# A change to a kernel

A Trainium2 kernel in Tile for eight cores. Each change is traced through the code before it is run; then its result is given, and at the end why.

## The inputs

From the reference program:

~~~python
kernel_name = 'mk_macaron_d2_jaxref_r8_f5cf4f'
~~~

The reference program's inputs, by name, type and shape, before any split over the cores:

~~~text
L0_attn_x: bfloat16 [16, 256, 128]
L0_attn_Wqa: bfloat16 [128, 64]
L0_attn_Wqb: bfloat16 [64, 128]
L0_attn_Wkva: bfloat16 [128, 32]
L0_attn_Wkvb: bfloat16 [32, 64]
L0_attn_Wout: bfloat16 [128, 128]
L0_attn_bout: bfloat16 [128]
L0_ffn_w_gate: bfloat16 [352, 128]
L0_ffn_w_up: bfloat16 [352, 128]
L0_ffn_w_down: bfloat16 [128, 352]
L1_attn_Wqkv: bfloat16 [128, 384]
L1_attn_bqkv: bfloat16 [384]
L1_attn_Wout: bfloat16 [128, 128]
L1_attn_bout: bfloat16 [128]
L1_ffn_router_w: bfloat16 [8, 128]
L1_ffn_w_gate: bfloat16 [8, 128, 512]
L1_ffn_w_up: bfloat16 [8, 128, 512]
L1_ffn_w_down: bfloat16 [8, 512, 128]
~~~

## The kernel

This version passes the check below.

~~~python
import numpy as np
from concourse import mybir
import concourse.bass as bass
F32 = mybir.dt.float32
F32R = mybir.dt.float32r
F16 = mybir.dt.float16
BF16 = mybir.dt.bfloat16
I16 = mybir.dt.int16
OP = mybir.AluOpType
ACT = mybir.ActivationFunctionType
AX = mybir.AxisListType
def input_shard_spec():
    return {"L0_attn_x": (("core_a", "core_b", "hbm"), None, None)}
def _host_consts():
    d = 8
    inv_freq = (1.0 / 10000.0 ** (np.arange(0, d, 2, dtype=np.float32) / d)).astype(np.float32)
    t = np.arange(256, dtype=np.float32)
    fr = np.outer(t, inv_freq).astype(np.float32)
    cos, sin = np.cos(fr), np.sin(fr)
    tab = np.zeros((128, 2, 16), np.float32)
    for tt in range(2):
        c, s = cos[tt * 128:(tt + 1) * 128], sin[tt * 128:(tt + 1) * 128]
        tab[:, tt, 0:8:2] = c
        tab[:, tt, 1:8:2] = c
        tab[:, tt, 8:16:2] = -s
        tab[:, tt, 9:16:2] = s
    return tab.reshape(128, 32)
def kernel(tc, ins, outs):
    nc = tc.nc
    import ml_dtypes
    V, S, G, T = nc.vector, nc.scalar, nc.gpsimd, nc.tensor
    ident_d = nc.inline_tensor(np.eye(128, dtype=np.float32).astype(ml_dtypes.bfloat16), name="ident_c")
    identf_d = nc.inline_tensor(np.eye(128, dtype=np.float32), name="identf_c")
    identh_d = nc.inline_tensor(np.eye(128, dtype=np.float16), name="identh_c")
    rope_d = nc.inline_tensor(_host_consts(), name="rope_c")
    sel = np.zeros((8, 8, 128), np.float32)
    for e in range(8):
        sel[e, e, :] = 1.0
    sel_d = nc.inline_tensor(sel.reshape(8, 1024).astype(ml_dtypes.bfloat16), name="sel_c")
    kk, qq = np.meshgrid(np.arange(128), np.arange(128), indexing="xy")
    NEG = -30000.0
    msk = np.zeros((128, 2, 128), np.float32)
    msk[:, 0, :] = np.where(kk > qq, NEG, 0.0)
    msk[:, 1, :] = np.where(kk < qq, NEG, 0.0)
    msk_d = nc.inline_tensor(msk.reshape(128, 256), name="mask_c")
    import contextlib
    st = contextlib.ExitStack()
    with st:
        cp = st.enter_context(tc.sbuf_pool(name="const", bufs=1))
        wk = st.enter_context(tc.sbuf_pool(name="work", bufs=1))
        ps = st.enter_context(tc.psum_pool(name="psum", bufs=2))
        def sb(shape, dt, name):
            return cp.tile(shape, dt, name=name)
        x_bf = sb([128, 4, 128], BF16, "x_bf")
        nc.sync.dma_start(out=x_bf[:], in_=ins["L0_attn_x"].rearrange("b (t p) e -> p (b t) e", p=128))
        wgu_n = sb([88, 8, 128], BF16, "wgu_n")
        nc.scalar.dma_start(out=wgu_n[:, 0:4, :], in_=ins["L0_ffn_w_gate"].rearrange("(c p) h -> p c h", p=88))
        nc.scalar.dma_start(out=wgu_n[:, 4:8, :], in_=ins["L0_ffn_w_up"].rearrange("(c p) h -> p c h", p=88))
        wd_n = sb([128, 352], BF16, "wd_n")
        nc.sync.dma_start(out=wd_n[:], in_=ins["L0_ffn_w_down"][:, :])
        ident = sb([128, 128], BF16, "ident")
        nc.sync.dma_start(out=ident[:], in_=ident_d[:, :])
        identh = sb([128, 128], F16, "identh")
        nc.sync.dma_start(out=identh[:], in_=identh_d[:, :])
        identf = sb([128, 128], F32, "identf")
        nc.sync.dma_start(out=identf[:], in_=identf_d[:, :])
        rope = sb([128, 2, 16], F32, "rope")
        nc.sync.dma_start(out=rope[:], in_=rope_d[:, :].rearrange("p (t c) -> p t c", t=2))
        wqa = sb([128, 64], BF16, "wqa")
        nc.sync.dma_start(out=wqa[:], in_=ins["L0_attn_Wqa"][:, :])
        wqb = sb([64, 128], BF16, "wqb")
        nc.sync.dma_start(out=wqb[:], in_=ins["L0_attn_Wqb"][:, :])
        wkva = sb([128, 32], BF16, "wkva")
        nc.sync.dma_start(out=wkva[:], in_=ins["L0_attn_Wkva"][:, :])
        wkvb = sb([32, 64], BF16, "wkvb")
        nc.sync.dma_start(out=wkvb[:], in_=ins["L0_attn_Wkvb"][:, :])
        wo0 = sb([128, 128], BF16, "wo0")
        nc.sync.dma_start(out=wo0[:], in_=ins["L0_attn_Wout"][:, :])
        bo0 = sb([1, 128], BF16, "bo0")
        nc.sync.dma_start(out=bo0[:], in_=ins["L0_attn_bout"][None, :])
        wqkv1 = sb([128, 384], BF16, "wqkv1")
        nc.sync.dma_start(out=wqkv1[:], in_=ins["L1_attn_Wqkv"][:, :])
        bq1 = sb([1, 384], BF16, "bq1")
        nc.sync.dma_start(out=bq1[:], in_=ins["L1_attn_bqkv"][None, :])
        wo1 = sb([128, 128], BF16, "wo1")
        nc.sync.dma_start(out=wo1[:], in_=ins["L1_attn_Wout"][:, :])
        bo1 = sb([1, 128], BF16, "bo1")
        nc.sync.dma_start(out=bo1[:], in_=ins["L1_attn_bout"][None, :])
        rw = sb([8, 128], BF16, "rw")
        nc.sync.dma_start(out=rw[:], in_=ins["L1_ffn_router_w"][:, :])
        selt = sb([8, 8, 128], BF16, "selt")
        nc.sync.dma_start(out=selt[:], in_=sel_d[:, :].rearrange("k (e m) -> k e m", e=8))
        maskt = sb([128, 2, 128], F32, "maskt")
        nc.sync.dma_start(out=maskt[:], in_=msk_d[:, :].rearrange("p (t c) -> p t c", t=2))
        mwg = sb([128, 8, 512], BF16, "mwg")
        mwu = sb([128, 8, 512], BF16, "mwu")
        mwd = sb([128, 8, 4, 128], BF16, "mwd")
        for h in range(2):
            es = slice(4 * h, 4 * h + 4)
            nc.sync.dma_start(out=mwg[:, es, :], in_=ins["L1_ffn_w_gate"][es].rearrange("e k f -> k e f"))
            nc.sync.dma_start(out=mwu[:, es, :], in_=ins["L1_ffn_w_up"][es].rearrange("e k f -> k e f"))
            nc.sync.dma_start(out=mwd[:, es], in_=ins["L1_ffn_w_down"][es].rearrange("e (c p) d -> p e c d", p=128))
        ones = sb([128, 512], BF16, "ones")
        V.memset(ones[:], 1.0)
        nhalf = sb([128, 4], F32, "nhalf")
        V.memset(nhalf[:], -0.5)
        zrow = sb([1, 512], BF16, "zrow")
        V.memset(zrow[:], 0.0)
        def bc(ap, n):
            return ap.unsqueeze(len(ap.shape)).to_broadcast(list(ap.shape) + [n])
        def quant(src, dst, P, nb, tag, floor=1e-12, bufs=1):
            amax = wk.tile([128, nb], F32, name="q_amax", tag=tag + "a", bufs=bufs)[:P]
            V.tensor_reduce(out=amax, in_=src, axis=AX.X, op=OP.max, apply_absolute_value=True)
            V.tensor_scalar(out=amax, in0=amax, scalar1=1.0 / 6.0, scalar2=floor, op0=OP.mult, op1=OP.max)
            inv = wk.tile([128, nb], F32, name="q_inv", tag=tag + "i", bufs=bufs)[:P]
            V.tensor_scalar(out=inv, in0=amax, scalar1=1.0 + 2.0 ** -16, scalar2=None, op0=OP.mult)
            V.reciprocal(out=inv, in_=inv)
            xn = wk.tile([128, nb, 16], F32, name="q_xn", tag={"wq1": "P0", "wq2": "P1"}.get(tag, tag + "x"), bufs=bufs)[:P]
            V.tensor_tensor(out=xn, in0=src, in1=bc(inv, 16), op=OP.mult)
            m = wk.tile([128, nb, 16], BF16, name="q_m", tag=tag + "m", bufs=bufs)[:P]
            V.tensor_scalar(out=m.bitcast(I16), in0=xn.bitcast(I16)[:, :, 1::2], scalar1=0x7F80, scalar2=None, op0=OP.bitwise_and)
            V.tensor_scalar(out=m, in0=m, scalar1=1.0, scalar2=96.0, op0=OP.max, op1=OP.mult)
            t = wk.tile([128, nb, 16], BF16, name="q_t", tag=tag + "t", bufs=bufs)[:P]
            V.tensor_tensor(out=t, in0=xn, in1=m, op=OP.add)
            V.tensor_tensor(out=t, in0=t, in1=m, op=OP.subtract)
            V.tensor_tensor(out=dst, in0=t, in1=bc(amax, 16), op=OP.mult)
        wgu_q = sb([88, 8, 128], F32, "wgu_q")
        quant(wgu_n[:].rearrange("p c (b k) -> p (c b) k", k=16), wgu_q[:].rearrange("p c (b k) -> p (c b) k", k=16), 88, 64, "wq1", bufs=1)
        wd_q = sb([128, 352], BF16, "wd_q")
        quant(wd_n[:].rearrange("p (b k) -> p b k", k=16), wd_q[:].rearrange("p (b k) -> p b k", k=16), 128, 22, "wq2", bufs=1)
        wguT = sb([128, 2, 352], F32R, "wguT")
        for c in range(8):
            pt = ps.tile([128, 88], F32, name="pt", tag="big", bufs=3)
            T.transpose(pt[:], wgu_q[:, c, :], identf[:88, :88])
            S.copy(out=wguT[:, c // 4, (c % 4) * 88:(c % 4) * 88 + 88], in_=pt[:])
        wdT = sb([128, 3, 128], BF16, "wdT")
        CH = [(0, 128), (128, 128), (256, 96)]
        for c, (o, n) in enumerate(CH):
            pt = ps.tile([128, 128], BF16, name="pt", tag="big", bufs=3)
            T.transpose(pt[:n, :], wd_q[:, o:o + n], ident[:])
            S.copy(out=wdT[:n, c, :], in_=pt[:n, :])
        w0 = sb([128, 192], F32R, "w0")
        pt = ps.tile([128, 128], BF16, name="pt", tag="big", bufs=3)
        T.transpose(pt[:64, :], wqa[:], ident[:])
        wqaT = sb([64, 128], BF16, "wqaT")
        S.copy(out=wqaT[:], in_=pt[:64, :])
        pt = ps.tile([128, 128], BF16, name="pt", tag="big", bufs=3)
        T.transpose(pt[:32, :], wkva[:], ident[:])
        wkvaT = sb([32, 128], BF16, "wkvaT")
        S.copy(out=wkvaT[:], in_=pt[:32, :])
        pw = ps.tile([128, 512], F32, name="pw", tag="acc")
        T.matmul(pw[:, 0:128], wqaT[:], wqb[:], start=True, stop=True)
        S.copy(out=w0[:, 0:128], in_=pw[:, 0:128])
        pw = ps.tile([128, 512], F32, name="pw", tag="acc")
        T.matmul(pw[:, 0:64], wkvaT[:], wkvb[:], start=True, stop=True)
        S.copy(out=w0[:, 128:192].rearrange("p (c f) -> p f c", c=2), in_=pw[:, 0:64].rearrange("p (f c) -> p f c", c=2))
        wqk1 = sb([128, 2, 4, 4, 32], BF16, "wqk1")
        G.memset(wqk1[:], 0.0)
        bqk1 = sb([1, 2, 4, 4, 32], BF16, "bqk1")
        G.memset(bqk1[:], 0.0)
        for c in range(2):
            G.tensor_copy(out=wqk1[:, c, :, :, 0:8], in_=wqkv1[:, c * 128:(c + 1) * 128].rearrange("p (i j d) -> p i j d", i=4, j=4))
            G.tensor_copy(out=bqk1[:, c, :, :, 0:8], in_=bq1[:, c * 128:(c + 1) * 128].rearrange("p (i j d) -> p i j d", i=4, j=4))
        pb = ps.tile([128, 512], F32, name="pb", tag="acc")
        for c in range(2):
            for i in range(4):
                T.matmul(pb[:, c * 4 + i:c * 4 + i + 1], bqk1[:, c, i].rearrange("p j d -> p (j d)"), ones[0:1, 0:1], start=True, stop=True)
        bcol = sb([128, 8], F32, "bcol")
        V.tensor_copy(out=bcol[:], in_=pb[:, 0:8])
        pbv = ps.tile([128, 512], F32, name="pbv", tag="acc")
        T.matmul(pbv[:, 0:128], bq1[:, 256:384], ones[0:1, 0:128], start=True, stop=True)
        bvb = sb([128, 128], BF16, "bvb")
        V.tensor_copy(out=bvb[:], in_=pbv[:, 0:128])
        bout = sb([128, 2, 128], F32, "bout")
        pbo = ps.tile([128, 512], F32, name="pbo", tag="acc")
        T.matmul(pbo[:, 0:128], ones[0:1, 0:128], bo0[:], start=True, stop=True)
        V.tensor_copy(out=bout[:, 0, :], in_=pbo[:, 0:128])
        pbo = ps.tile([128, 512], F32, name="pbo", tag="acc")
        T.matmul(pbo[:, 0:128], ones[0:1, 0:128], bo1[:], start=True, stop=False)
        T.matmul(pbo[:, 0:128], bvb[:], wo1[:], start=False, stop=True)
        V.tensor_copy(out=bout[:, 1, :], in_=pbo[:, 0:128])
        pt = ps.tile([128, 128], BF16, name="pt", tag="big", bufs=3)
        T.transpose(pt[:, 0:8], rw[:], ident[:8, :8])
        rwT = sb([128, 8], BF16, "rwT")
        S.copy(out=rwT[:], in_=pt[:, 0:8])
        qpad = [sb([128, 2, 5, 4, 32], F16, f"qpad{b}") for b in range(2)]
        vaug0 = [sb([128, 2, 4, 9], F16, f"vaug0{b}") for b in range(2)]
        vaug1 = [sb([128, 2, 16, 9], F16, f"vaug1{b}") for b in range(2)]
        for b in range(2):
            G.memset(qpad[b][:], 0.0)
            G.memset(vaug0[b][:], 1.0)
            G.memset(vaug1[b][:], 1.0)
        lall = sb([128, 4, 32], F32, "lall")
        def wt(shape, dt, name, b, bufs=1):
            return wk.tile(shape, dt, name=name, tag=f"{name}{b}", bufs=bufs)
        def big(shape, dt, name):
            return ps.tile(shape, dt, name=name, tag="big", bufs=3)
        def acc(shape, dt, name):
            return ps.tile(shape, dt, name=name, tag="acc", bufs=2)
        def lnorm(xin, b, dt):
            stt = wt([128, 2, 6], F32, "ln_st", b)
            mv = wt([128, 2, 2], F32, "ln_mv", b)
            for i in range(2):
                V.bn_stats(out=stt[:, i, :], in_=xin[:, i, :])
            for i in range(2):
                V.bn_aggr(out=mv[:, i, :], in_=stt[:, i, :])
            rs = wt([128, 2], F32, "ln_rs", b)
            V.tensor_scalar(out=rs[:], in0=mv[:, :, 1], scalar1=1e-5, scalar2=None, op0=OP.add)
            G.tensor_tensor(out=rs[:], in0=rs[:], in1=nhalf[:, 0:2], op=OP.pow)
            xn = wt([128, 2, 128], dt, "ln_xn" + ("f" if dt == F32 else "b"), b)
            for i in range(2):
                V.tensor_scalar(out=xn[:, i, :], in0=xin[:, i, :], scalar1=mv[:, i, 0:1], scalar2=rs[:, i:i + 1], op0=OP.subtract, op1=OP.mult)
            return xn
        def transp(src, b, f32):
            pt = big([128, 256], F32 if f32 else BF16, "ptx")
            for i in range(2):
                T.transpose(pt[:, i * 128:(i + 1) * 128], src[:, i, :], identf[:] if f32 else ident[:])
            o = wt([128, 256], F32R if f32 else BF16, "xT" + ("f" if f32 else "b"), b)
            S.copy(out=o[:], in_=pt[:])
            return o
        def ffn(b, xin, xout):
            xn = lnorm(xin, b, F32)
            yield
            xq = wt([128, 2, 128], F32, "xq", b)
            quant(xn[:].rearrange("p n (b k) -> p (n b) k", k=16), xq[:].rearrange("p n (b k) -> p (n b) k", k=16), 128, 16, f"qx{b}")
            yield
            xqT = transp(xq, b, True)
            h = wt([128, 2, 352], F32, "ffn_h", b)
            for i in range(2):
                gu = big([128, 2, 512], F32, "gu")
                for c in range(2):
                    T.matmul(gu[:, c, 0:352], xqT[:, i * 128:(i + 1) * 128], wguT[:, c, :], start=True, stop=True)
                th = wt([128, 352], F32, "ffn_t", b, 2)
                S.activation(out=th[:], in_=gu[:, 0, 0:352], func=ACT.Tanh, scale=0.5)
                V.scalar_tensor_tensor(out=h[:, i, :], in0=th[:], scalar=1.0, in1=gu[:, 0, 0:352], op0=OP.add, op1=OP.mult)
                V.tensor_tensor(out=h[:, i, :], in0=h[:, i, :], in1=gu[:, 1, 0:352], op=OP.mult)
                yield
            hq = wt([128, 2, 352], BF16, "ffn_hq", b)
            hqT = wt([128, 2, 3, 128], BF16, "ffn_hqT", b)
            for i in range(2):
                quant(h[:, i].rearrange("p (b k) -> p b k", k=16), hq[:, i].rearrange("p (b k) -> p b k", k=16), 128, 22, f"qh{b}{i}", floor=2e-12)
                pt = big([128, 512], BF16, "pth")
                for c, (o, n) in enumerate(CH):
                    T.transpose(pt[:n, c * 128:(c + 1) * 128], hq[:, i, o:o + n], ident[:])
                S.copy(out=hqT[:, i, 0:2, :], in_=pt[:, 0:256].rearrange("p (c t) -> p c t", c=2))
                S.copy(out=hqT[:96, i, 2, :], in_=pt[:96, 256:384])
                y = acc([128, 128], F32, "ffn_y")
                for c, (o, n) in enumerate(CH):
                    T.matmul(y[:], hqT[:n, i, c, :], wdT[:n, c, :], start=(c == 0), stop=(c == 2))
                V.scalar_tensor_tensor(out=xout[:, i, :], in0=y[:], scalar=0.25, in1=xin[:, i, :], op0=OP.mult, op1=OP.add)
                yield
        def row_max(scores_for):
            mT = wk.tile([128, 4, 256], BF16, name="mT", tag="mT")
            for qb in range(2):
                mpad = wk.tile([128, 4, 4, 32], BF16, name="mpad", tag="mpad")
                V.memset(mpad[:], 0.0)
                mx = wk.tile([128, 4, 4], F32, name="mx", tag="mx")
                for i in range(4):
                    for j in range(4):
                        srow = wk.tile([128, 256], F32, name="srow", tag="srow", bufs=2)
                        nk = scores_for(qb, i, j, srow)
                        V.reduce_max(out=mx[:, i, j:j + 1], in_=srow[:, 0:nk], axis=AX.X)
                V.tensor_scalar(out=mpad[:, :, :, 0], in0=mx[:], scalar1=-1.0, scalar2=None, op0=OP.mult)
                pt = big([128, 512], BF16, "ptm")
                for i in range(4):
                    T.transpose(pt[:, i * 128:(i + 1) * 128], mpad[:, i].rearrange("p j d -> p (j d)"), ident[:])
                S.copy(out=mT[:, :, qb * 128:(qb + 1) * 128], in_=pt[:].rearrange("p (i q) -> p i q", i=4))
            return mT
        def out_proj(av, xb, xout, wo, b, slot):
            l = lall[:, slot, :]
            V.tensor_copy(out=l.rearrange("p (t h) -> p t h", t=2), in_=av[:, :, :, 8])
            r = wt([128, 32], F32, "rl", b)
            V.reciprocal(out=r[:], in_=l)
            O = wt([128, 2, 128], F16, "O", b)
            V.tensor_tensor(out=O[:].rearrange("p t (h d) -> p t h d", d=8), in0=av[:, :, :, 0:8], in1=bc(r[:].rearrange("p (t h) -> p t h", t=2), 8), op=OP.mult)
            pt = big([128, 256], F16, "pto")
            for t in range(2):
                T.transpose(pt[:, t * 128:(t + 1) * 128], O[:, t, :], identh[:])
            OT = wt([128, 256], F16, "OT", b)
            S.copy(out=OT[:], in_=pt[:])
            y = acc([128, 2, 128], F32, "yo")
            for t in range(2):
                T.matmul(y[:, t, :], OT[:, t * 128:(t + 1) * 128], wo[:], start=True, stop=True)
            V.tensor_tensor(out=xout, in0=y[:], in1=xb[:], op=OP.add)
        def attn0(b, xin, xout, safe):
            xn = lnorm(xin, b, F32)
            yield
            xnT = transp(xn, b, True)
            xb = wt([128, 2, 128], F32, "xb", b)
            G.tensor_tensor(out=xb[:], in0=xin, in1=bout[:, 0:1, :].to_broadcast([128, 2, 128]), op=OP.add)
            pq = acc([128, 2, 256], F32, "pq")
            for t in range(2):
                T.matmul(pq[:, t, 0:192], xnT[:, t * 128:(t + 1) * 128], w0[:], start=True, stop=True)
            yield
            r1 = wt([128, 2, 20, 8], F32, "rope1", b)
            r2 = wt([128, 2, 20, 8], F32, "rope2", b)
            qk = pq[:, :, 0:160].rearrange("p t (h d) -> p t h d", d=8)
            V.tensor_tensor(out=r1[:], in0=qk, in1=rope[:, :, 0:8].unsqueeze(2).to_broadcast([128, 2, 20, 8]), op=OP.mult)
            V.tensor_tensor(out=r2[:, :, :, 0:8:2], in0=qk[:, :, :, 1:8:2], in1=rope[:, :, 8:16:2].unsqueeze(2).to_broadcast([128, 2, 20, 4]), op=OP.mult)
            V.tensor_tensor(out=r2[:, :, :, 1:8:2], in0=qk[:, :, :, 0:8:2], in1=rope[:, :, 9:16:2].unsqueeze(2).to_broadcast([128, 2, 20, 4]), op=OP.mult)
            S.copy(out=vaug0[b][:, :, :, 0:8], in_=pq[:, :, 160:192].rearrange("p t (j d) -> p t j d", d=8))
            V.tensor_tensor(out=qpad[b][:, :, 4, :, 0:8], in0=r1[:, :, 16:20, :], in1=r2[:, :, 16:20, :], op=OP.add)
            QT = wt([128, 5, 256], F16, "QT0", b)
            for t in range(2):
                V.tensor_tensor(out=qpad[b][:, t, 0:4, :, 0:8].rearrange("p i j d -> p j i d"),
                                in0=r1[:, t, 0:16, :].rearrange("p (j i) d -> p j i d", j=4),
                                in1=r2[:, t, 0:16, :].rearrange("p (j i) d -> p j i d", j=4), op=OP.add)
                pt = big([128, 640], F16, "ptq")
                for i in range(5):
                    T.transpose(pt[:, i * 128:(i + 1) * 128], qpad[b][:, t, i].rearrange("p j d -> p (j d)"), identh[:])
                S.copy(out=QT[:, :, t * 128:(t + 1) * 128], in_=pt[:].rearrange("p (i q) -> p i q", i=5))
                yield
            sc = 8 ** -0.5
            mT = None
            if safe:
                def scores_for(qb, i, j, srow):
                    pS = big([128, 512], F32, "pS")
                    nk = 128 * (qb + 1)
                    T.matmul(pS[:, 0:nk], QT[32 * j:32 * j + 8, i, qb * 128:(qb + 1) * 128], QT[32 * j:32 * j + 8, 4, 0:nk], start=True, stop=True)
                    if qb:
                        V.tensor_copy(out=srow[:, 0:128], in_=pS[:, 0:128])
                    V.tensor_tensor(out=srow[:, qb * 128:qb * 128 + 128], in0=pS[:, qb * 128:qb * 128 + 128], in1=maskt[:, 0, :], op=OP.add)
                    return nk
                mT = row_max(scores_for)
            Pall = wt([128, 4, 4, 4, 128], BF16, "P", b)
            blocks = ((0, 0), (0, 1), (1, 1))
            for bi, (kb, qb) in enumerate(blocks):
                P = Pall[:, bi]
                for jj in range(2):
                    pS = big([128, 2, 512], F32, "sc0")
                    for j2 in range(2):
                        j = jj * 2 + j2
                        T.matmul(pS[:, j2, :], QT[32 * j:32 * j + 8, 4, kb * 128:(kb + 1) * 128], QT[32 * j:32 * j + 8, 0:4, qb * 128:(qb + 1) * 128], start=True, stop=not safe)
                        if safe:
                            T.matmul(pS[:, j2, :], ones[32 * j:32 * j + 1, 0:128], mT[32 * j:32 * j + 1, :, qb * 128:(qb + 1) * 128], start=False, stop=True)
                    S.activation(out=P[:, jj * 2:jj * 2 + 2].rearrange("p j i q -> p j (i q)"), in_=pS[:], func=ACT.Exp, scale=sc)
                    if kb == qb:
                        pp = P[:, jj * 2:jj * 2 + 2].rearrange("p j i q -> p (j i) q")
                        G.affine_select(out=pp, in_=pp, pattern=[[0, 8], [1, 128]], compare_op=OP.is_ge, fill=0.0, base=0, channel_multiplier=-1)
                    yield
            av = acc([128, 2, 16, 16], F32, "av")
            for j in range(4):
                for i in range(4):
                    h = 4 * j + i
                    T.matmul(av[:, 0, h, 0:9], Pall[:, 0, j, i, :], vaug0[b][:, 0, j, :], start=True, stop=True)
                    T.matmul(av[:, 1, h, 0:9], Pall[:, 1, j, i, :], vaug0[b][:, 0, j, :], start=True, stop=False)
                    T.matmul(av[:, 1, h, 0:9], Pall[:, 2, j, i, :], vaug0[b][:, 1, j, :], start=False, stop=True)
                yield
            out_proj(av, xb, xout, wo0, b, b)
            yield
        def attn1(b, xin, xout, safe):
            xn = lnorm(xin, b, BF16)
            yield
            xnT = transp(xn, b, False)
            xb = wt([128, 2, 128], F32, "xb", b)
            G.tensor_tensor(out=xb[:], in0=xin, in1=bout[:, 1:2, :].to_broadcast([128, 2, 128]), op=OP.add)
            QK = wt([128, 2, 4, 256], F16, "QK1", b)
            for c in (1, 0):
                pq = big([128, 4, 256], F32, "pq1")
                for i in range(4):
                    T.matmul(pq[:, i, :], wqk1[:, c, i].rearrange("p j d -> p (j d)"), xnT[:], start=True, stop=False)
                    T.matmul(pq[:, i, :], bqk1[:, c, i].rearrange("p j d -> p (j d)"), ones[0:1, 0:256], start=False, stop=True)
                (S.copy if c else V.tensor_copy)(out=QK[:, c], in_=pq[:])
            pv = acc([128, 2, 128], F32, "pv1")
            for t in range(2):
                T.matmul(pv[:, t, :], xnT[:, t * 128:(t + 1) * 128], wqkv1[:, 256:384], start=True, stop=True)
            V.tensor_copy(out=vaug1[b][:, :, :, 0:8], in_=pv[:].rearrange("p t (h d) -> p t h d", d=8))
            yield
            sc = float(np.float32(1.0 / np.sqrt(128)))
            mT = None
            if safe:
                def scores_for(qb, i, j, srow):
                    pS = big([128, 512], F32, "pS")
                    T.matmul(pS[:, 0:256], QK[32 * j:32 * j + 8, 0, i, qb * 128:(qb + 1) * 128], QK[32 * j:32 * j + 8, 1, i, :], start=True, stop=True)
                    V.tensor_copy(out=srow[:, qb * 128:qb * 128 + 128], in_=pS[:, qb * 128:qb * 128 + 128])
                    o = 128 * (1 - qb)
                    V.tensor_tensor(out=srow[:, o:o + 128], in0=pS[:, o:o + 128], in1=maskt[:, qb, :], op=OP.add)
                    return 256
                mT = row_max(scores_for)
            Pall = wt([128, 2, 4, 4, 256], BF16, "P", b)
            for i0 in range(0, 4, 2):
                for kb in range(2):
                    for jj in range(2):
                        pS = big([128, 2, 2, 256], F32, "sc1")
                        for di in range(2):
                            i = i0 + di
                            for j2 in range(2):
                                j = jj * 2 + j2
                                T.matmul(pS[:, j2, di, :], QK[32 * j:32 * j + 8, 1, i, kb * 128:(kb + 1) * 128], QK[32 * j:32 * j + 8, 0, i, :], start=True, stop=not safe)
                                if safe:
                                    T.matmul(pS[:, j2, di, :], ones[32 * j:32 * j + 1, 0:128], mT[32 * j:32 * j + 1, i, :], start=False, stop=True)
                        S.activation(out=Pall[:, kb, i0:i0 + 2, jj * 2:jj * 2 + 2, :].rearrange("p i j q -> p j i q"), in_=pS[:], func=ACT.Exp, scale=sc)
                        yield
                    ob = 1 - kb
                    pp = Pall[:, kb, i0:i0 + 2, :, ob * 128:(ob + 1) * 128].rearrange("p i j q -> p (i j) q")
                    sgn = 1 if kb == 0 else -1
                    G.affine_select(out=pp, in_=pp, pattern=[[0, 8], [-sgn, 128]], compare_op=OP.is_ge, fill=0.0, base=0, channel_multiplier=sgn)
            av = acc([128, 2, 16, 16], F32, "av")
            for h in range(16):
                i, j = h // 4, h % 4
                for qb in range(2):
                    for kb in range(2):
                        T.matmul(av[:, qb, h, 0:9], Pall[:, kb, i, j, qb * 128:(qb + 1) * 128], vaug1[b][:, kb, h, :], start=(kb == 0), stop=(kb == 1))
                if h % 4 == 3:
                    yield
            out_proj(av, xb, xout, wo1, b, 2 + b)
            yield
        def moe(b, xin, xout):
            xn = lnorm(xin, b, BF16)
            yield
            xnT = transp(xn, b, False)
            lg = big([128, 2, 8], F32, "lg")
            for i in range(2):
                T.matmul(lg[:, i, :], xnT[:, i * 128:(i + 1) * 128], rwT[:], start=True, stop=True)
            l = wt([128, 2, 8], F32, "l", b)
            V.tensor_copy(out=l[:], in_=lg[:])
            top = wt([128, 2, 8], F32, "top", b)
            for i in range(2):
                V.max(out=top[:, i, :], in_=l[:, i, :])
            sm = wt([128, 2], F32, "sm", b)
            V.tensor_tensor(out=sm[:], in0=top[:, :, 0], in1=top[:, :, 1], op=OP.add)
            d = wt([128, 2, 8], F32, "d", b)
            V.scalar_tensor_tensor(out=d[:], in0=l[:], scalar=2.0, in1=bc(sm[:], 8), op0=OP.mult, op1=OP.subtract)
            th = wt([128, 2, 8], F32, "th", b)
            S.activation(out=th[:], in_=d[:], func=ACT.Tanh, scale=0.5)
            mk = wt([128, 2, 8], F32, "mk", b)
            V.tensor_tensor(out=mk[:], in0=l[:], in1=top[:, :, 1:2].to_broadcast([128, 2, 8]), op=OP.is_ge)
            cw = wt([128, 2, 8], BF16, "cw", b)
            V.scalar_tensor_tensor(out=cw[:], in0=th[:], scalar=1.0, in1=mk[:], op0=OP.add, op1=OP.mult)
            pc = big([128, 256], BF16, "pc")
            for i in range(2):
                T.transpose(pc[:8, i * 128:(i + 1) * 128], cw[:, i, :], ident[:])
            cwT = wt([8, 256], BF16, "cwT", b)
            V.tensor_copy(out=cwT[:], in_=pc[:8, :])
            yield
            y = acc([128, 256], F32, "moe_y")
            T.matmul(y[:], zrow[:, 0:128], zrow[:, 0:256], start=True, stop=False, skip_group_check=True)
            xs = wt([128, 8, 256], BF16, "xs", b)
            for e in range(8):
                if e % 4 == 0:
                    pcb = big([128, 4, 256], F32, "pcb")
                    for k in range(4):
                        T.matmul(pcb[:, k, :], selt[:, e + k, :], cwT[:], start=True, stop=True)
                    V.tensor_tensor(out=xs[:, e:e + 4, :], in0=pcb[:], in1=xnT[:].unsqueeze(1).to_broadcast([128, 4, 256]), op=OP.mult)
                for c2 in range(2):
                    gu = big([128, 2, 2, 256], F32, "gum")
                    for c in range(2):
                        cc = (c2 * 2 + c) * 128
                        T.matmul(gu[:, 0, c, :], mwg[:, e, cc:cc + 128], xnT[:], start=True, stop=True)
                    for c in range(2):
                        cc = (c2 * 2 + c) * 128
                        T.matmul(gu[:, 1, c, :], mwu[:, e, cc:cc + 128], xs[:, e, :], start=True, stop=True)
                    sl = wt([128, 2, 256], BF16, "sl", b, 3)
                    S.activation(out=sl[:], in_=gu[:, 0], func=ACT.Silu)
                    h = wt([128, 2, 256], BF16, "hm", b, 3)
                    V.tensor_tensor(out=h[:], in0=sl[:], in1=gu[:, 1], op=OP.mult)
                    for c in range(2):
                        for i in range(2):
                            T.matmul(y[:, i * 128:(i + 1) * 128], h[:, c, i * 128:(i + 1) * 128], mwd[:, e, c2 * 2 + c, :], start=False, stop=(e == 7 and c2 == 1 and c == 1), skip_group_check=True)
                    yield
            V.scalar_tensor_tensor(out=xout, in0=y[:].rearrange("p (n d) -> p n d", n=2), scalar=0.25, in1=xin, op0=OP.mult, op1=OP.add)
            yield
        def run(*gens):
            live = [(g if isinstance(g, tuple) else (g, 1)) for g in gens]
            while live:
                nxt = []
                for g, n in live:
                    ok = True
                    for _ in range(n):
                        try:
                            next(g)
                        except StopIteration:
                            ok = False
                            break
                    if ok:
                        nxt.append((g, n))
                live = nxt
        xr = [sb([128, 4, 128], F32, f"xr{i}") for i in range(5)]
        fin = sb([128, 4, 128], BF16, "fin")
        def sl_(t, b):
            return t[:, 2 * b:2 * b + 2, :]
        def seq(*gs):
            for g in gs:
                yield from g
        def trunk(safe):
            F1 = [ffn(b, sl_(x_bf, b), sl_(xr[0], b)) for b in range(2)]
            A0 = [attn0(b, sl_(xr[0], b), sl_(xr[1], b), safe) for b in range(2)]
            F2 = [ffn(b, sl_(xr[1], b), sl_(xr[2], b)) for b in range(2)]
            M1 = [moe(b, sl_(xr[2], b), sl_(xr[3], b)) for b in range(2)]
            A1 = [attn1(b, sl_(xr[3], b), sl_(xr[4], b), safe) for b in range(2)]
            M2 = [moe(b, sl_(xr[4], b), sl_(fin, b)) for b in range(2)]
            if safe:
                for b in range(2):
                    run(seq(F1[b], A0[b], F2[b], M1[b], A1[b], M2[b]))
                return
            run(F1[0])
            run((A0[0], 2), F1[1])
            run((A0[1], 2), F2[0])
            run((M1[0], 2), F2[1])
            run(M1[1])
            run(A1[0], A1[1])
            run(M2[0], M2[1])
        trunk(False)
        okt = sb([128, 128], F32, "okt")
        okl = sb([128, 1], F32, "okl")
        lf = lall[:].rearrange("p s c -> p (s c)")
        V.tensor_scalar(out=okt[:], in0=lf, scalar1=1e-25, scalar2=None, op0=OP.is_ge)
        V.scalar_tensor_tensor(out=okt[:], in0=lf, scalar=1e25, in1=okt[:], op0=OP.is_le, op1=OP.mult)
        V.tensor_reduce(out=okl[:], in_=okt[:], axis=AX.X, op=OP.min)
        pk = big([128, 512], F32, "pk")
        onesf = sb([128, 1], F32, "onesf")
        V.memset(onesf[:], 1.0)
        T.matmul(pk[0:1, 0:1], okl[:], onesf[:], start=True, stop=True)
        nok = sb([1, 1], mybir.dt.int32, "nok")
        V.tensor_copy(out=nok[:], in_=pk[0:1, 0:1])
        cnt = nc.values_load(nok[0:1, 0:1], min_val=0, max_val=128)
        with tc.If(cnt < 128):
            trunk(True)
        every = sb([128, 8, 512], BF16, "every")
        with tc.collective(replica_groups=[list(range(8))], shared_outs=[every[:]], sems=1) as cc:
            (recv,) = cc.sems
            cc.remote_dma_broadcast_einops(every[:], fin[:].rearrange("p n d -> p (n d)"), remote_sem=recv, repeat="R p f -> S p R f")
            cc.wait_inc(recv, 16, acquire=[every[:]])
        ov = outs[0].rearrange("(r b) (t p) e -> p r b t e", r=8, p=128)
        for r in range(8):
            eng = nc.sync if r % 2 else nc.scalar
            eng.dma_start(out=ov[:, r], in_=every[:, r, :].rearrange("p (b t e) -> p b t e", b=2, t=2))
~~~

## The check

Each version is built for the chip and then run in the instruction-level simulator with its race detector on. The run must end, and the outputs must be finite and agree with the reference within bounds. A version can fail by a data race, a semaphore race, a deadlock, NaN or inf, wrong values, a read of memory that it has not written, or a refusal by the build. The simulator fills memory that was never written with NaN and refuses most reads of bytes that still belong to an earlier tile. Tile gives a tile its slot at its first write; tiles of one tag take their slots in the order in which the code first writes them, while other ready work may be reordered; a deadlock over slots is found when the kernel is built.

## Change 1, to the kernel above

~~~diff
--- before.py
+++ after.py
@@ -88,8 +88,9 @@
         nc.sync.dma_start(out=bo1[:], in_=ins["L1_attn_bout"][None, :])
         rw = sb([8, 128], BF16, "rw")
         nc.sync.dma_start(out=rw[:], in_=ins["L1_ffn_router_w"][:, :])
-        selt = sb([8, 8, 128], BF16, "selt")
-        nc.sync.dma_start(out=selt[:], in_=sel_d[:, :].rearrange("k (e m) -> k e m", e=8))
+        selt = sb([128, 8, 128], BF16, "selt")
+        G.memset(selt[:], 0.0)
+        nc.sync.dma_start(out=selt[0:8], in_=sel_d[:, :].rearrange("k (e m) -> k e m", e=8))
         maskt = sb([128, 2, 128], F32, "maskt")
         nc.sync.dma_start(out=maskt[:], in_=msk_d[:, :].rearrange("p (t c) -> p t c", t=2))
         mwg = sb([128, 8, 512], BF16, "mwg")
@@ -104,7 +105,7 @@
         V.memset(ones[:], 1.0)
         nhalf = sb([128, 4], F32, "nhalf")
         V.memset(nhalf[:], -0.5)
-        zrow = sb([1, 512], BF16, "zrow")
+        zrow = sb([128, 256], BF16, "zrow")
         V.memset(zrow[:], 0.0)
         def bc(ap, n):
             return ap.unsqueeze(len(ap.shape)).to_broadcast(list(ap.shape) + [n])
@@ -156,17 +157,11 @@
         S.copy(out=w0[:, 128:192].rearrange("p (c f) -> p f c", c=2), in_=pw[:, 0:64].rearrange("p (f c) -> p f c", c=2))
         wqk1 = sb([128, 2, 4, 4, 32], BF16, "wqk1")
         G.memset(wqk1[:], 0.0)
-        bqk1 = sb([1, 2, 4, 4, 32], BF16, "bqk1")
+        bqk1 = sb([128, 2, 4, 4, 32], BF16, "bqk1")
         G.memset(bqk1[:], 0.0)
         for c in range(2):
             G.tensor_copy(out=wqk1[:, c, :, :, 0:8], in_=wqkv1[:, c * 128:(c + 1) * 128].rearrange("p (i j d) -> p i j d", i=4, j=4))
-            G.tensor_copy(out=bqk1[:, c, :, :, 0:8], in_=bq1[:, c * 128:(c + 1) * 128].rearrange("p (i j d) -> p i j d", i=4, j=4))
-        pb = ps.tile([128, 512], F32, name="pb", tag="acc")
-        for c in range(2):
-            for i in range(4):
-                T.matmul(pb[:, c * 4 + i:c * 4 + i + 1], bqk1[:, c, i].rearrange("p j d -> p (j d)"), ones[0:1, 0:1], start=True, stop=True)
-        bcol = sb([128, 8], F32, "bcol")
-        V.tensor_copy(out=bcol[:], in_=pb[:, 0:8])
+            G.tensor_copy(out=bqk1[0:1, c, :, :, 0:8], in_=bq1[:, c * 128:(c + 1) * 128].rearrange("p (i j d) -> p i j d", i=4, j=4))
         pbv = ps.tile([128, 512], F32, name="pbv", tag="acc")
         T.matmul(pbv[:, 0:128], bq1[:, 256:384], ones[0:1, 0:128], start=True, stop=True)
         bvb = sb([128, 128], BF16, "bvb")
@@ -190,7 +185,15 @@
             G.memset(qpad[b][:], 0.0)
             G.memset(vaug0[b][:], 1.0)
             G.memset(vaug1[b][:], 1.0)
+        cwTs = [sb([128, 256], BF16, f"cwT{b}") for b in range(2)]
+        for b in range(2):
+            G.memset(cwTs[b][:], 0.0)
         lall = sb([128, 4, 32], F32, "lall")
+        log = {}
+        def note(key, ins):
+            log.setdefault(key, []).append(ins)
+        def after(x, y):
+            tc.add_manual_dep(x.ins, y.ins.name, mybir.DependencyInfo(mybir.DependencyClass.NoSync, mybir.DependencyReason.DATA), reason="table order")
         def wt(shape, dt, name, b, bufs=1):
             return wk.tile(shape, dt, name=name, tag=f"{name}{b}", bufs=bufs)
         def big(shape, dt, name):
@@ -330,10 +333,10 @@
                     pS = big([128, 2, 512], F32, "sc0")
                     for j2 in range(2):
                         j = jj * 2 + j2
-                        T.matmul(pS[:, j2, :], QT[32 * j:32 * j + 8, 4, kb * 128:(kb + 1) * 128], QT[32 * j:32 * j + 8, 0:4, qb * 128:(qb + 1) * 128], start=True, stop=not safe)
+                        note(("a0p", b, safe), T.matmul(pS[:, j2, :], QT[32 * j:32 * j + 8, 4, kb * 128:(kb + 1) * 128], QT[32 * j:32 * j + 8, 0:4, qb * 128:(qb + 1) * 128], start=True, stop=not safe))
                         if safe:
                             T.matmul(pS[:, j2, :], ones[32 * j:32 * j + 1, 0:128], mT[32 * j:32 * j + 1, :, qb * 128:(qb + 1) * 128], start=False, stop=True)
-                    S.activation(out=P[:, jj * 2:jj * 2 + 2].rearrange("p j i q -> p j (i q)"), in_=pS[:], func=ACT.Exp, scale=sc)
+                    note(("a0", b, safe), S.activation(out=P[:, jj * 2:jj * 2 + 2].rearrange("p j i q -> p j (i q)"), in_=pS[:], func=ACT.Exp, scale=sc))
                     if kb == qb:
                         pp = P[:, jj * 2:jj * 2 + 2].rearrange("p j i q -> p (j i) q")
                         G.affine_select(out=pp, in_=pp, pattern=[[0, 8], [1, 128]], compare_op=OP.is_ge, fill=0.0, base=0, channel_multiplier=-1)
@@ -359,7 +362,7 @@
                 pq = big([128, 4, 256], F32, "pq1")
                 for i in range(4):
                     T.matmul(pq[:, i, :], wqk1[:, c, i].rearrange("p j d -> p (j d)"), xnT[:], start=True, stop=False)
-                    T.matmul(pq[:, i, :], bqk1[:, c, i].rearrange("p j d -> p (j d)"), ones[0:1, 0:256], start=False, stop=True)
+                    T.matmul(pq[:, i, :], bqk1[:, c, i].rearrange("p j d -> p (j d)"), ones[:, 0:256], start=False, stop=True)
                 (S.copy if c else V.tensor_copy)(out=QK[:, c], in_=pq[:])
             pv = acc([128, 2, 128], F32, "pv1")
             for t in range(2):
@@ -386,15 +389,16 @@
                             i = i0 + di
                             for j2 in range(2):
                                 j = jj * 2 + j2
-                                T.matmul(pS[:, j2, di, :], QK[32 * j:32 * j + 8, 1, i, kb * 128:(kb + 1) * 128], QK[32 * j:32 * j + 8, 0, i, :], start=True, stop=not safe)
+                                note(("a1p", b, safe), T.matmul(pS[:, j2, di, :], QK[32 * j:32 * j + 8, 1, i, kb * 128:(kb + 1) * 128], QK[32 * j:32 * j + 8, 0, i, :], start=True, stop=not safe))
                                 if safe:
                                     T.matmul(pS[:, j2, di, :], ones[32 * j:32 * j + 1, 0:128], mT[32 * j:32 * j + 1, i, :], start=False, stop=True)
-                        S.activation(out=Pall[:, kb, i0:i0 + 2, jj * 2:jj * 2 + 2, :].rearrange("p i j q -> p j i q"), in_=pS[:], func=ACT.Exp, scale=sc)
+                        note(("a1", b, safe), S.activation(out=Pall[:, kb, i0:i0 + 2, jj * 2:jj * 2 + 2, :].rearrange("p i j q -> p j i q"), in_=pS[:], func=ACT.Exp, scale=sc))
                         yield
                     ob = 1 - kb
                     pp = Pall[:, kb, i0:i0 + 2, :, ob * 128:(ob + 1) * 128].rearrange("p i j q -> p (i j) q")
                     sgn = 1 if kb == 0 else -1
                     G.affine_select(out=pp, in_=pp, pattern=[[0, 8], [-sgn, 128]], compare_op=OP.is_ge, fill=0.0, base=0, channel_multiplier=sgn)
+            yield "s"
             av = acc([128, 2, 16, 16], F32, "av")
             for h in range(16):
                 i, j = h // 4, h % 4
@@ -405,7 +409,7 @@
                     yield
             out_proj(av, xb, xout, wo1, b, 2 + b)
             yield
-        def moe(b, xin, xout):
+        def moe(b, xin, xout, key):
             xn = lnorm(xin, b, BF16)
             yield
             xnT = transp(xn, b, False)
@@ -430,11 +434,11 @@
             pc = big([128, 256], BF16, "pc")
             for i in range(2):
                 T.transpose(pc[:8, i * 128:(i + 1) * 128], cw[:, i, :], ident[:])
-            cwT = wt([8, 256], BF16, "cwT", b)
-            V.tensor_copy(out=cwT[:], in_=pc[:8, :])
-            yield
+            cwT = cwTs[b]
+            V.tensor_copy(out=cwT[0:8, :], in_=pc[:8, :])
+            yield "h"
             y = acc([128, 256], F32, "moe_y")
-            T.matmul(y[:], zrow[:, 0:128], zrow[:, 0:256], start=True, stop=False, skip_group_check=True)
+            T.matmul(y[:], ident[:], zrow[:], start=True, stop=False, skip_group_check=True)
             xs = wt([128, 8, 256], BF16, "xs", b)
             for e in range(8):
                 if e % 4 == 0:
@@ -446,12 +450,12 @@
                     gu = big([128, 2, 2, 256], F32, "gum")
                     for c in range(2):
                         cc = (c2 * 2 + c) * 128
-                        T.matmul(gu[:, 0, c, :], mwg[:, e, cc:cc + 128], xnT[:], start=True, stop=True)
+                        note((key, b, "p"), T.matmul(gu[:, 0, c, :], mwg[:, e, cc:cc + 128], xnT[:], start=True, stop=True))
                     for c in range(2):
                         cc = (c2 * 2 + c) * 128
-                        T.matmul(gu[:, 1, c, :], mwu[:, e, cc:cc + 128], xs[:, e, :], start=True, stop=True)
+                        note((key, b, "p"), T.matmul(gu[:, 1, c, :], mwu[:, e, cc:cc + 128], xs[:, e, :], start=True, stop=True))
                     sl = wt([128, 2, 256], BF16, "sl", b, 3)
-                    S.activation(out=sl[:], in_=gu[:, 0], func=ACT.Silu)
+                    note((key, b), S.activation(out=sl[:], in_=gu[:, 0], func=ACT.Silu))
                     h = wt([128, 2, 256], BF16, "hm", b, 3)
                     V.tensor_tensor(out=h[:], in0=sl[:], in1=gu[:, 1], op=OP.mult)
                     for c in range(2):
@@ -460,20 +464,23 @@
                     yield
             V.scalar_tensor_tensor(out=xout, in0=y[:].rearrange("p (n d) -> p n d", n=2), scalar=0.25, in1=xin, op0=OP.mult, op1=OP.add)
             yield
-        def run(*gens):
-            live = [(g if isinstance(g, tuple) else (g, 1)) for g in gens]
+        def mix(*parts):
+            live = list(parts)
             while live:
                 nxt = []
-                for g, n in live:
+                for g, n, stop in live:
                     ok = True
                     for _ in range(n):
                         try:
-                            next(g)
+                            y = next(g)
                         except StopIteration:
                             ok = False
                             break
+                        if y is not None and y == stop:
+                            ok = False
+                            break
                     if ok:
-                        nxt.append((g, n))
+                        nxt.append((g, n, stop))
                 live = nxt
         xr = [sb([128, 4, 128], F32, f"xr{i}") for i in range(5)]
         fin = sb([128, 4, 128], BF16, "fin")
@@ -486,35 +493,49 @@
             F1 = [ffn(b, sl_(x_bf, b), sl_(xr[0], b)) for b in range(2)]
             A0 = [attn0(b, sl_(xr[0], b), sl_(xr[1], b), safe) for b in range(2)]
             F2 = [ffn(b, sl_(xr[1], b), sl_(xr[2], b)) for b in range(2)]
-            M1 = [moe(b, sl_(xr[2], b), sl_(xr[3], b)) for b in range(2)]
+            M1 = [moe(b, sl_(xr[2], b), sl_(xr[3], b), ("m1", safe)) for b in range(2)]
             A1 = [attn1(b, sl_(xr[3], b), sl_(xr[4], b), safe) for b in range(2)]
-            M2 = [moe(b, sl_(xr[4], b), sl_(fin, b)) for b in range(2)]
+            M2 = [moe(b, sl_(xr[4], b), sl_(fin, b), ("m2", safe)) for b in range(2)]
             if safe:
                 for b in range(2):
-                    run(seq(F1[b], A0[b], F2[b], M1[b], A1[b], M2[b]))
+                    mix((seq(F1[b], A0[b], F2[b], M1[b], A1[b], M2[b]), 1, None))
                 return
-            run(F1[0])
-            run((A0[0], 2), F1[1])
-            run((A0[1], 2), F2[0])
-            run((M1[0], 2), F2[1])
-            run(M1[1])
-            run(A1[0], A1[1])
-            run(M2[0], M2[1])
+            mix((F1[0], 1, None))
+            mix((A0[0], 2, None), (F1[1], 1, None))
+            mix((A0[1], 2, None), (F2[0], 1, None))
+            mix((M1[0], 2, None), (F2[1], 1, None))
+            mix((A1[0], 1, "s"), (M1[1], 1, "h"))
+            mix((M1[1], 2, None), (A1[0], 1, None))
+            mix((A1[1], 1, "s"), (M2[0], 1, "h"))
+            mix((M2[0], 2, None), (A1[1], 1, None))
+            flag()
+            mix((M2[1], 1, None))
+            m1, m2 = ("m1", False), ("m2", False)
+            after(log[m1, 0][0], log["a0", 1, False][-1])
+            after(log[m1, 1][0], log["a1", 0, False][-1])
+            after(log["a1", 1, False][0], log[m1, 1][-1])
+            after(log[m2, 0][0], log["a1", 1, False][-1])
+            after(log[m1, 0, "p"][0], log["a0p", 1, False][-1])
+            after(log[m1, 1, "p"][0], log["a1p", 0, False][-1])
+            after(log["a1p", 1, False][0], log[m1, 1, "p"][-1])
+            after(log[m2, 0, "p"][0], log["a1p", 1, False][-1])
+        cntv = []
+        def flag():
+            okt = sb([128, 128], F32, "okt")
+            okl = sb([128, 1], F32, "okl")
+            lf = lall[:].rearrange("p s c -> p (s c)")
+            V.tensor_scalar(out=okt[:], in0=lf, scalar1=1e-25, scalar2=None, op0=OP.is_ge)
+            V.scalar_tensor_tensor(out=okt[:], in0=lf, scalar=1e25, in1=okt[:], op0=OP.is_le, op1=OP.mult)
+            V.tensor_reduce(out=okl[:], in_=okt[:], axis=AX.X, op=OP.min)
+            pk = big([128, 512], F32, "pk")
+            onesf = sb([128, 1], F32, "onesf")
+            V.memset(onesf[:], 1.0)
+            T.matmul(pk[0:1, 0:1], okl[:], onesf[:], start=True, stop=True)
+            nok = sb([1, 1], mybir.dt.int32, "nok")
+            V.tensor_copy(out=nok[:], in_=pk[0:1, 0:1])
+            cntv.append(nc.values_load(nok[0:1, 0:1], min_val=0, max_val=128))
         trunk(False)
-        okt = sb([128, 128], F32, "okt")
-        okl = sb([128, 1], F32, "okl")
-        lf = lall[:].rearrange("p s c -> p (s c)")
-        V.tensor_scalar(out=okt[:], in0=lf, scalar1=1e-25, scalar2=None, op0=OP.is_ge)
-        V.scalar_tensor_tensor(out=okt[:], in0=lf, scalar=1e25, in1=okt[:], op0=OP.is_le, op1=OP.mult)
-        V.tensor_reduce(out=okl[:], in_=okt[:], axis=AX.X, op=OP.min)
-        pk = big([128, 512], F32, "pk")
-        onesf = sb([128, 1], F32, "onesf")
-        V.memset(onesf[:], 1.0)
-        T.matmul(pk[0:1, 0:1], okl[:], onesf[:], start=True, stop=True)
-        nok = sb([1, 1], mybir.dt.int32, "nok")
-        V.tensor_copy(out=nok[:], in_=pk[0:1, 0:1])
-        cnt = nc.values_load(nok[0:1, 0:1], min_val=0, max_val=128)
-        with tc.If(cnt < 128):
+        with tc.If(cntv[0] < 128):
             trunk(True)
         every = sb([128, 8, 512], BF16, "every")
         with tc.collective(replica_groups=[list(range(8))], shared_outs=[every[:]], sems=1) as cc:
~~~

### Trace

1. The hunks in order.
 - `selt` grows to [128,8,128]: a GpSimd memset, then a DMA into rows 0..7.
 - `zrow` becomes [128,256].
 - `bqk1` becomes 128 rows, with its bias copied into row 0; the `pb`/`bcol` block (one "acc" tile) goes.
 - `cwTs`, two persistent [128,256] tiles, are zeroed; helpers `log`, `note`, `after` are added.
 - Score matmuls and Exp activations of both attentions are noted.
 - The QK bias matmul takes `ones[:, 0:256]`; attn1 yields "s" before `av`.
 - `moe` takes a key, uses `cwTs[b]`, yields "h" and seeds `y` with `ident` by `zrow`; gate and up matmuls and Silu are noted.
 - `run` becomes `mix` with a stop value.
 - `trunk` is re-ordered, calls `flag()` before `M2[1]`, and adds eight edges. `flag` holds the old check and `values_load`.

2. Widened contractions: does any row carry NaN or a nonzero value? For `T.matmul(pcb[:, k, :], selt[:, e + k, :], cwT[:], ...)` K is now 128. `G.memset(selt[:], 0.0)` writes all rows and the DMA overwrites 0..7; these overlap, and Tile orders that WAW pair. `cwTs[b]` gets a full memset and `V.tensor_copy(out=cwT[0:8, :], in_=pc[:8, :])` touches only rows 0..7. Rows 8..127 give 0*0, so row e alone is selected as before. Both operands are bf16 starting at partition 0.

3. QK bias: `bqk1[:, c, i]` is [128,4,32], rearranged to [128,128], against `ones[:, 0:256]`, output [128,256]. `ones` is [128,512], fully set to 1.0. Row 0 holds the bias and rows 1..127 are memset zero, so the sum equals the old one-row product. The copy's shapes are [1,4,4,8] on both sides, in SBUF, which GpSimd may use. The memset-then-copy order is a tracked dependency.

4. Accumulator seed: `T.matmul(y[:], ident[:], zrow[:], start=True, ...)` computes identity-transposed times zeros, [128,256] of 0.0. `ident` comes by DMA and `zrow` by a whole-tile memset. The Trainium skill's PSUM page says a first_mm matmul clears the has_written bits of the whole bank on the written quadrants, then writes. It covers all 256 columns, so later `start=False` matmuls add onto 0. `y` occupies its own acc bank, so no other group's bits are cleared.

5. Removed `pb`/`bcol`: is `bcol` read elsewhere? Bias is added by the `bqk1` matmul, and no printed line reads `bcol`. No wait was written by hand there. The acc tag just loses one early tile.

6. Space: an SBUF tile with fewer partitions already reserves its bytes on all of them, so `selt` stays 2048 bytes per partition. `zrow` drops from 1024 to 512, `bcol` goes, and `cwT` moves from the work to the const pool at the same 512 bytes each. Growth is nil.

7. Persistent `cwTs[b]`: M1[b] reads it in `pcb` at e=0 and e=4; M2[b] writes it later. M2[0] starts after M1[0] ended, M2[1] after M1[1]. The tile is the same object, so WAR is tracked. The safe trunk reuses it inside the `If`, and rows 8..127 stay zero.

8. `mix` control. In `mix((A1[0], 1, "s"), (M1[1], 1, "h"))` ordinary yields give None and pass the test; "h" drops M1[1] with its generator paused after `cwT`, and "s" drops A1[0] before `av`. The next mix resumes both. With stop None, `y == stop` is false for a string, so `M1[0]` and the safe `seq` run on to StopIteration. Nothing is skipped. Data order: A1[0] needs M1[0], finished in the prior mix; M1[1] needs F2[1], finished there too; A1[1] starts once M1[1] has ended; M2[0] after A1[0].

9. Acc slots (2). While A1[0] runs to "s", `pv1` takes a slot and is released by the `vaug1` copy; M1[1] holds none at "h". Resumed, M1[1] goes first: `moe_y` takes one, then `av` the other. `yo` comes third: can it starve? Its matmuls need `OT`, which needs `O`, and `lall` and `O` are the last readers of `av`, so that slot is free before `yo`'s first write. `moe_y` stays in its slot through 16 expert steps and the final DVE read. The M2[0]/A1[1] pair repeats this; M2[1] runs alone. No circular need appears.

10. Big slots (3, two banks each; 6 + 2 = 8 banks). `pcb`, `gum`, `sc1` and `pq1` are each written and read between two yields, so no big tile crosses into the other generator. In issue order every tile's readers precede the next allocation by that generator, and interleaving adds no backward need. Work tags carry b: A1[0] uses suffix 0 and M1[1] suffix 1, so `xTb1` remains M1[1]'s until it ends.

11. Edges: could they form a cycle? `after(x, y)` passes `x.ins` as from and y's name as to, named as x following y. The pairs are: M1[0] first Silu after A0[1] last Exp; M1[1] first after A1[0] last; A1[1] first after M1[1] last; M2[0] first after A1[1] last; the same four for matmuls. In each, y was issued earlier in the code: A0[1] is in mix 3 and M1[0] in mix 4; A1[0] reaches "s" before M1[1]'s experts begin; M1[1] completes before A1[1] starts; A1[1] reaches "s" before M2[0]'s experts. All eight agree with program order, in which data needs and slot orders also run, so that order remains a legal schedule. Each pair lies on one engine, ACT or PE, so NoSync omits no needed cross-engine wait. These edges add to the tracked ones and remove none.

12. Keys: `moe` logs `(key, b)` and `(key, b, "p")` with key `("m1", False)`; `log[m1, 0, "p"]` is the same tuple. `log["a0", 1, False]` matches `("a0", b, safe)`. No KeyError follows. The Bass and Tile notes print the dependency call with an instruction and a name; `.ins` is the attribute this code relies on for it, which remains a small unknown.

13. `flag` and `cntv` are bound before `trunk(False)` runs. All four `lall` slots are written by then: A0[0], A0[1], A1[0], and A1[1], whose generator ended in the mix just before. `nok` depends only on earlier work, so loading the register before `M2[1]` cannot wait on `M2[1]`. `cntv[0]` has one entry because the safe trunk returns before `flag()`. If the fallback runs, it rewrites `fin` before the broadcast.

14. Weighing: the riskiest new access is the 128-row read of `cwTs` and `selt`, closed by the two full memsets in step 2. The eight edges are the riskiest scheduling change, closed by their agreement with code order in step 11. What remains is the builder's treatment of the manual edges and of a mid-trunk register load, against which no printed line speaks. The forecast is a pass.

Verdict before the run: it passes the check (chance of passing: 88 in 100).

### Result

The version passed the check.

## Why change 1 passed

A near version deadlocked:

~~~text
concourse.bass_interp.DeadlockException: Deadlock detected!
Core 0, ins I-1336, InstMatmult from kernel.py::452 deadlocked waiting for instruction I-1469, InstMatmult from kernel.py::392 to start in instruction I-1336
Core 0, ins I-1337, InstMatmult from kernel.py::452 deadlocked waiting for instruction I-1336, InstMatmult from kernel.py::452 to start in instruction I-1337
Core 0, ins I-1338, InstMatmult from kernel.py::455 deadlocked waiting for instruction I-1336, InstMatmult from kernel.py::452 to start in instruction I-1338
Core 0, ins I-1338, InstMatmult from kernel.py::455 deadlocked waiting for instruction I-1337, InstMatmult from kernel.py::452 to start in instruction I-1338
[cut]
~~~

From that version to this one:

~~~diff
--- before.py
+++ after.py
@@ -399,4 +399,5 @@
                     sgn = 1 if kb == 0 else -1
                     G.affine_select(out=pp, in_=pp, pattern=[[0, 8], [-sgn, 128]], compare_op=OP.is_ge, fill=0.0, base=0, channel_multiplier=sgn)
+            yield "s"
             av = acc([128, 2, 16, 16], F32, "av")
             for h in range(16):
@@ -436,5 +437,5 @@
             cwT = cwTs[b]
             V.tensor_copy(out=cwT[0:8, :], in_=pc[:8, :])
-            yield
+            yield "h"
             y = acc([128, 256], F32, "moe_y")
             T.matmul(y[:], ident[:], zrow[:], start=True, stop=False, skip_group_check=True)
@@ -464,18 +465,21 @@
             V.scalar_tensor_tensor(out=xout, in0=y[:].rearrange("p (n d) -> p n d", n=2), scalar=0.25, in1=xin, op0=OP.mult, op1=OP.add)
             yield
-        def run(*gens):
-            live = [(g if isinstance(g, tuple) else (g, 1)) for g in gens]
+        def mix(*parts):
+            live = list(parts)
             while live:
                 nxt = []
-                for g, n in live:
+                for g, n, stop in live:
                     ok = True
                     for _ in range(n):
                         try:
-                            next(g)
+                            y = next(g)
                         except StopIteration:
                             ok = False
                             break
+                        if y is not None and y == stop:
+                            ok = False
+                            break
                     if ok:
-                        nxt.append((g, n))
+                        nxt.append((g, n, stop))
                 live = nxt
         xr = [sb([128, 4, 128], F32, f"xr{i}") for i in range(5)]
@@ -495,14 +499,16 @@
             if safe:
                 for b in range(2):
-                    run(seq(F1[b], A0[b], F2[b], M1[b], A1[b], M2[b]))
+                    mix((seq(F1[b], A0[b], F2[b], M1[b], A1[b], M2[b]), 1, None))
                 return
-            run(F1[0])
-            run((A0[0], 2), F1[1])
-            run((A0[1], 2), F2[0])
-            run((M1[0], 2), F2[1])
-            run(A1[0], M1[1])
-            run((A1[1], 1), (M2[0], 2))
+            mix((F1[0], 1, None))
+            mix((A0[0], 2, None), (F1[1], 1, None))
+            mix((A0[1], 2, None), (F2[0], 1, None))
+            mix((M1[0], 2, None), (F2[1], 1, None))
+            mix((A1[0], 1, "s"), (M1[1], 1, "h"))
+            mix((M1[1], 2, None), (A1[0], 1, None))
+            mix((A1[1], 1, "s"), (M2[0], 1, "h"))
+            mix((M2[0], 2, None), (A1[1], 1, None))
             flag()
-            run(M2[1])
+            mix((M2[1], 1, None))
             m1, m2 = ("m1", False), ("m2", False)
             after(log[m1, 0][0], log["a0", 1, False][-1])
~~~

The riskiest place is `after(log[m1, 1, "p"][0], log["a1p", 0, False][-1])`: M1[1]'s first gate matmul must follow A1[0]'s last score matmul. It holds because the code now issues them in that order. `yield "s"` follows all eight score steps, `yield "h"` precedes the experts, and `mix((A1[0], 1, "s"), (M1[1], 1, "h"))` ends before `mix((M1[1], 2, None), (A1[0], 1, None))` resumes the experts.

The near version used `run(A1[0], M1[1])`. In its third round A1[0] issued one score step and M1[1] then issued its first gate matmul, so seven score steps came later in the code. The edge made the earlier matmul wait for the later one. The message says this: I-1336 waits for I-1469 to start; counted from the hunk headers, line 452 of the near version is the gate matmul and line 392 the score matmul of `attn1`, which fits M1[1] and A1[0].

The return arm is cut. Likely it is the "big" tag: `gum` and `sc1` share it, and its tiles are first written in code order, so the later `sc1` tiles cannot pass the held `gum`. That slot rule comes from the statement of the check; the backward edge comes from the code and the message.

`run((A1[1], 1), (M2[0], 2))` had the same fault, with all eight score steps after M2[0]'s first gate; the printed part does not show it.

On a chip. No chip run of this version is shown, and a pass in the simulator leaves that open.

The trace in hindsight. The forecast was right. Step 11 decided it, by matching all eight edges to the issue order; step 8 supplied the stop points it relies on. Step 12 left `.ins` and the dependency call as a small unknown, and step 14 the builder's treatment of manual edges and of the register load inside `trunk`; the result settles these for build and simulator. Step 11 named the cycle question but did not say which interleaving would create one.

To carry over. When manual edges order instructions of interleaved generators that share a pool tag, list for each edge which end the code issues first: an edge that makes an earlier-issued instruction wait for a later-issued one can close a cycle with the tag's first-write order.
